# A change to a kernel

A Trainium2 kernel in raw Bass. Each change is traced through the code before it is run; then its result is given, and at the end why.

## The inputs

The reference program's inputs, by name, type and shape:

~~~text
x: float32 [128, 64, 128]
ctx_1024: float32 [128, 64, 128]
mask_1x1xSxS2_ik0: int32 [1, 1, 64, 64]
L0_attn_Wq: float32 [128, 128]
L0_attn_Wk: float32 [128, 128]
L0_attn_Wv: float32 [128, 128]
L0_attn_Wo: float32 [128, 128]
L0_xattn_Wq: float32 [128, 128]
L0_xattn_bq: float32 [128]
L0_xattn_Wk: float32 [128, 128]
L0_xattn_bk: float32 [128]
L0_xattn_Wv: float32 [128, 128]
L0_xattn_bv: float32 [128]
L0_xattn_Wo: float32 [128, 128]
L0_xattn_bo: float32 [128]
L0_ffn_gate_W: float32 [8, 128]
L0_ffn_gate_b: float32 [8]
L0_ffn_wi_W: float32 [512, 128]
L0_ffn_wi_b: float32 [512]
L0_ffn_wo_W: float32 [128, 512]
L0_ffn_wo_b: float32 [128]
L0_ffn_lora_A: float32 [8, 4, 128]
L0_ffn_lora_B: float32 [8, 512, 4]
L1_attn_Wq: float32 [128, 128]
L1_attn_bq: float32 [128]
L1_attn_Wk: float32 [128, 32]
L1_attn_bk: float32 [32]
L1_attn_Wv: float32 [128, 32]
L1_attn_bv: float32 [32]
L1_attn_Wc: float32 [32, 64]
L1_attn_We: float32 [64, 32]
L1_attn_Wo: float32 [128, 128]
L1_attn_bo: float32 [128]
L1_attn_gamma: float32 [128]
L1_attn_beta: float32 [128]
L1_xattn_Wq: float32 [128, 128]
L1_xattn_Wkv: float32 [256, 128]
L1_xattn_Wout: float32 [128, 128]
L1_xattn_lna_g: float32 [128]
L1_xattn_lna_b: float32 [128]
L1_xattn_lnb_g: float32 [8]
L1_xattn_lnb_b: float32 [8]
L1_xattn_Wqh: float32 [8, 8]
L1_xattn_bqh: float32 [8]
L1_xattn_Wkh: float32 [8, 8]
L1_xattn_bkh: float32 [8]
L1_xattn_Wvh: float32 [8, 8]
L1_xattn_bvh: float32 [8]
L1_xattn_theta: float32 []
L1_xattn_threshold: float32 []
L1_xattn_factor: float32 []
L1_xattn_temp: float32 []
L1_ffn_cn_w1: float32 [128, 128]
L1_ffn_cn_b1: float32 [128]
L1_ffn_cn_w2: float32 [128, 64]
L1_ffn_cn_b2: float32 [64]
L1_ffn_cn_w3: float32 [64, 32]
L1_ffn_cn_b3: float32 [32]
L1_ffn_cn_w4: float32 [32, 1]
L1_ffn_cn_b4: float32 [1]
L1_ffn_gc_w1: float32 [128, 64]
L1_ffn_gc_b1: float32 [64]
L1_ffn_gc_w2: float32 [64, 32]
L1_ffn_gc_b2: float32 [32]
L1_ffn_gc_w3: float32 [32, 1]
L1_ffn_gc_b3: float32 [1]
L1_ffn_adaptive_range: float32 [1]
L2_attn_m1_in_w: float32 [512, 128]
L2_attn_m1_conv_w: float32 [256, 4]
L2_attn_m1_conv_b: float32 [256]
L2_attn_m1_xproj_w: float32 [40, 256]
L2_attn_m1_dt_w: float32 [256, 8]
L2_attn_m1_dt_b: float32 [256]
L2_attn_m1_Alog: float32 [256, 16]
L2_attn_m1_D: float32 [256]
L2_attn_m1_out_w: float32 [128, 256]
L2_attn_m2_in_w: float32 [512, 128]
L2_attn_m2_conv_w: float32 [256, 4]
L2_attn_m2_conv_b: float32 [256]
L2_attn_m2_xproj_w: float32 [40, 256]
L2_attn_m2_dt_w: float32 [256, 8]
L2_attn_m2_dt_b: float32 [256]
L2_attn_m2_Alog: float32 [256, 16]
L2_attn_m2_D: float32 [256]
L2_attn_m2_out_w: float32 [128, 256]
L2_attn_norm_g: float32 [128]
L2_attn_norm_b: float32 [128]
L2_attn_ffn_g: float32 [128]
L2_attn_ffn_b: float32 [128]
L2_attn_ff1_w: float32 [512, 128]
L2_attn_ff1_b: float32 [512]
L2_attn_ff2_w: float32 [128, 512]
L2_attn_ff2_b: float32 [128]
L2_xattn_Wq: float32 [128, 512]
L2_xattn_Wk: float32 [128, 512]
L2_xattn_Wv: float32 [128, 512]
L2_xattn_Wo: float32 [512, 128]
L2_xattn_bo: float32 [128]
L2_ffn_w_router: float32 [128]
L2_ffn_W_qkv: float32 [384, 128]
L2_ffn_W_out: float32 [128, 128]
L2_ffn_g1: float32 [128]
L2_ffn_g2: float32 [128]
L2_ffn_W1: float32 [341, 128]
L2_ffn_W2: float32 [341, 128]
L2_ffn_W3: float32 [128, 341]
L3_attn_W_qkv: float32 [128, 4096]
L3_attn_W_out: float32 [2048, 128]
L3_xattn_wq_w: float32 [128, 128]
L3_xattn_wq_b: float32 [128]
L3_xattn_wk_w: float32 [128, 128]
L3_xattn_wk_b: float32 [128]
L3_xattn_wv_w: float32 [128, 128]
L3_xattn_wv_b: float32 [128]
L3_xattn_out_w: float32 [128, 128]
L3_xattn_out_b: float32 [128]
L3_ffn_router_w: float32 [128, 8]
L3_ffn_w1: float32 [8, 128, 256]
L3_ffn_w2: float32 [8, 256, 128]
~~~

## The kernel

This version passes the check below. Parts that the changes do not touch are left out, as marked.

~~~python
import math
from contextlib import ExitStack
import numpy as np
import concourse.bass as bass
from concourse import mybir
from concourse.alu_op_type import AluOpType as ALU
F32 = mybir.dt.float32
BF16 = mybir.dt.bfloat16
I32 = mybir.dt.int32
ACT = mybir.ActivationFunctionType
AX = mybir.AxisListType.X
P = 128
D = 128
S = 64
TPG = 4
GT = TPG * P
# ... lines 17 to 20 left out
        def sb(name, shape, dt=F32):
            return ctx.enter_context(nc.sbuf_tensor(name, shape, dt))
        self.nc, self.NG, self.NT = nc, groups, groups * TPG
        pad = self.NT + 2 * TPG
        self.X = sb("X", [P, pad, D])
        self.Y = sb("Y", [P, pad, D])
# ... lines 27 to 32 left out
        self.ident = sb("ident", [P, P])
# ... lines 34 to 42 left out
    def sb(self, name, shape, dt=F32):
        return self.ctx.enter_context(self.nc.sbuf_tensor(f"{self.name}_{name}", shape, dt))
    def ps(self, name, shape):
        return self.ctx.enter_context(self.nc.psum_tensor(f"{self.name}_{name}", shape, F32))
    def sem(self, name):
        self.sems.append(self.nc.alloc_semaphore(name=f"{self.name}_{name}"))
        return self.sems[-1]
def bc(ap, shape):
    return ap.to_broadcast(shape)
# ... lines 52 to 90 left out
    def __init__(self, C, sc, eps, second=None):
        self.C, self.eps, self.second = C, eps, second
        self.shifted, self.rooted = sc.sem("shifted_var"), sc.sem("rooted_var")
    def dve(self, dve):
        C, nc = self.C, self.C.nc
# ... lines 96 to 120 left out
        self.C, self.eps, self.mean_square = C, eps, mean_square
        self.shifted, self.rooted = sc.sem("shifted_var"), sc.sem("rooted_var")
    def dve(self, dve):
        C, nc = self.C, self.C.nc
# ... lines 125 to 142 left out
NH, HD = 16, 8
# ... lines 144 to 148 left out
def attn16_table(C, name, mode, W, kT_dram=None):
    nc = C.nc
    rope, mask, rank = mode == "rope", mode == "mask", mode == "rank"
    cross = mode in ("ctx", "mask")
    UC = UT * P
# ... lines 154 to 157 left out
        sb, ps, sem = sc.sb, sc.ps, sc.sem
# ... lines 159 to 175 left out
        xn, xnT = sb("xn", [P, UT, D]), sb("xnT", [P, 2, UC])
# ... lines 177 to 204 left out
        out_done, out_read, scaled, begun = sem("out_done"), sem("out_read"), sem("scaled"), sem("begun")
# ... lines 206 to 693 left out
def attn16_linear(C, name, W):
    nc = C.nc
    UC = UT * P
# ... lines 697 to 701 left out
        sb, ps, sem = sc.sb, sc.ps, sc.sem
# ... lines 703 to 706 left out
        both, bv32w = sb("both", [32, D]), sb("bv32w", [32, P])
        wk, wv, bk, bv = sb("wk", [P, D]), sb("wv", [P, D]), sb("bk", [P, 1]), sb("bv", [P, D])
        xn, xnT = sb("xn", [P, 2, UT, D]), sb("xnT", [P, 2, UC])
# ... lines 710 to 727 left out
        out_done, out_read, scaled, begun = sem("out_done"), sem("out_read"), sem("scaled"), sem("begun")
# ... lines 729 to 991 left out
        self.C, self.nc, self.bank, self.src, self.scale, self.shift = C, C.nc, bank, src, scale, shift
        self.xn, self.xnT = sc.sb("xn", [P, TPG, D]), sc.sb("xnT", [P, GT])
# ... lines 994 to 1021 left out
def rows(t, i):
    return t[:, bass.ds(i * TPG, TPG), :]
PAIR = 2 * TPG
# ... lines 1025 to 1031 left out
        loaded, begun = sc.sem("loaded"), sc.sem("begun")
# ... lines 1033 to 1076 left out
def gated_ffn(C, name, W):
# ... lines 1078 to 1080 left out
    NF = len(chunks)
    with ExitStack() as ctx:
        sc = Scope(nc, ctx, name)
        sb, ps, sem = sc.sb, sc.ps, sc.sem
# ... lines 1085 to 1088 left out
        ps_j, ps_o = ps("ps_j", [P, GT]), ps("ps_o", [P, GT])
# ... lines 1090 to 1153 left out
NE = 8
# ... lines 1155 to 1166 left out
def lora_ffn(C, name, W):
    nc = C.nc
    F = W["wi"].shape[1]
    NF = F // P
    R = W["B"].shape[0] // NF
# ... lines 1172 to 1174 left out
        sb, ps, sem = sc.sb, sc.ps, sc.sem
        wi, wo, ga, lb = sb("wi", [P, F]), sb("wo", [P, NF, D]), sb("ga", [P, NE + R]), sb("lb", [P, P])
        gb, wib, wob, falling = sb("gb", [P, NE]), sb("wib", [P, NF]), sb("wob", [P, D]), sb("falling", [P, NE])
        xn, xnT = sb("xn", [P, TPG, D]), sb("xnT", [P, 2, GT])
        logits, onehot = sb("logits", [P, TPG, NE]), sb("onehot", [P, TPG, NE])
        best, place = sb("best", [P, TPG]), sb("place", [P, TPG])
        low, lowT = sb("low", [P, TPG, NF, R]), sb("lowT", [P, GT])
        hid = sb("hid", [P, NF, GT])
        st, mv = sb("st", [P, TPG, 6]), sb("mv", [P, TPG, 2])
        ps_j, ps_o = ps("ps_j", [P, GT]), ps("ps_o", [P, GT])
# ... lines 1185 to 1190 left out
        begun = sem("begun")
# ... lines 1192 to 1275 left out
            def front(j):
                for p in range(TPG):
                    n = j * TPG + p
                    last = nc.vector.tensor_scalar(xn[:, p, :], C.X[:, n, :], C.RS[:, bass.ds(n, 1)],
                                                   C.NM[:, bass.ds(n, 1)], ALU.mult, ALU.add)
                last.then_inc(xn_ready, 1)
# ... lines 1282 to 1306 left out
def topk_ffn(C, name, W):
    nc = C.nc
    F = W["w1"].shape[2]
    NF = F // P
    with ExitStack() as ctx:
        sc = Scope(nc, ctx, name)
        sb, ps, sem = sc.sb, sc.ps, sc.sem
        w1, w2, wr = sb("w1", [P, NE, F]), sb("w2", [P, NE, NF, D]), sb("wr", [P, NE])
        falling = sb("falling", [P, NE])
        prob, rest = sb("prob", [P, TPG, NE]), sb("rest", [P, TPG, NE])
# ... lines 1317 to 1322 left out
        ps_j = ps("ps_j", [P, GT])
# ... lines 1324 to 1433 left out
def attn64(C, name, W, groups_of_heads, q_per_kv, kT_dram=None):
# ... lines 1435 to 1443 left out
    START = [("q", n, 0) for n in range(NJ)] + [("k", n, 0) for n in range(NK)] + [("v", n, 0) for n in range(NV)]
    START += [("q", n, 1) for n in range(2)]
    HALF0 = len(START) // 2
    MID = PER // 2
    PAIRS_ = 2 * HG
    NX = 2 * PAIRS_
    with ExitStack() as ctx:
        sc = Scope(nc, ctx, name)
        sb, ps, sem = sc.sb, sc.ps, sc.sem
# ... lines 1453 to 1457 left out
        xn, xnT = sb("xn", [P, TPG, D]), sb("xnT", [P, 2, GT])
# ... lines 1459 to 1465 left out
        ps_out, ps_j = ps("ps_out", [P, TPG, D]), ps("ps_j", [P, GT])
        spare = [ps_j[:], ps_o[:, 0, :], ps_o[:, 1, :], ps_t[:, 0, :], ps_t[:, 1, :]]
        bank = [ps_j[:]] + [ps_o[:, n, :] for n in range(MID - 1)] + [ps_j[:]] + [ps_t[:, n, :] for n in range(MID - 1)]
# ... lines 1469 to 1475 left out
        out_done, out_read, begun, scaled_rows = sem("out_done"), sem("out_read"), sem("begun"), sem("scaled_rows")
# ... lines 1477 to 1515 left out
            def hold():
                pe.sem_inc(begun, 1)
            def project(kind, n, g, hg, par, gpar, to):
                if kind == "q":
                    last = nc.tensor.matmul(to, wq[:, hg * NJ + n, :], xnT[:, gpar, :], start=True, stop=True)
                elif kind == "k":
                    last = nc.tensor.matmul(to, wk[:, hg * NK + n, :], kvb[:, gpar, :], start=True, stop=True)
                else:
                    for q in range(VSEQ):
                        for half in range(2):
                            last = nc.tensor.matmul(
                                to[HW * half:HW * half + HW, q * NK * HW:(q + 1) * NK * HW],
                                kvb[:, gpar, (n * VSEQ + q) * S:(n * VSEQ + q + 1) * S],
                                wv[:, half, hg * NK * HW:(hg + 1) * NK * HW], start=True, stop=True)
                last.then_inc(proj_done, 1)
# ... lines 1531 to 1660 left out
        def take_chunk(eng, copy, scaled, x, s, k):
            kind, n, ahead = chunks(s)[k]
            eng.wait_ge(proj_done, chunk_count(x, k))
            take(eng, copy, scaled, kind, n, (s // 2 + ahead) % 2, bank[k]).then_inc(taken[k % 2], 1)
        def take_start(eng, copy, scaled, odd):
            for n in range(odd, len(START), 2):
                kind, m, pp = START[n]
# ... lines 1668 to 1738 left out
        def _(dve):
# ... lines 1740 to 1744 left out
            def shift(x, s):
                out = s1[:, s % 2, :, :, :]
                raw = ps_s[:].rearrange("p a (t j k) -> p t a j k", t=UT, k=S)
                halves = out.rearrange("p t (j a) k -> p t a j k", a=2)
# ... lines 1749 to 1806 left out
def coupled_ffn(C, name, W):
    nc = C.nc
    NSET, NPAIR = 4, C.NG // 2
    PT, PC = 2 * TPG, 2 * GT
# ... lines 1811 to 1814 left out
    with ExitStack() as ctx:
        sc = Scope(nc, ctx, name)
        sb, ps, sem = sc.sb, sc.ps, sc.sem
# ... lines 1818 to 1821 left out
        perm, reach, pick = sb("perm", [P, P]), sb("reach", [P, 1]), sb("pick", [P, 2])
# ... lines 1823 to 1825 left out
        xn = sb("xn", [P, 2, PT, D])
# ... lines 1827 to 1829 left out
        bank = ps("bank", [P, NSET, 2, GT])
# ... lines 1831 to 1844 left out
        first = [j // NSET * STEPS + OFFSET[j % NSET] for j in range(NPAIR)]
# ... lines 1846 to 1852 left out
        def _(sp):
            for to, of in loads:
                sp.dma_start(to, of).then_inc(loaded, 16)
        @block.tensor
        def _(pe):
# ... lines 1858 to 1865 left out
            def global_layer(n, to, w, of):
                pe.wait_ge(g_act, n)
                nc.tensor.matmul(to, w, of, start=True, stop=True).then_inc(g_done, 1)
# ... lines 1869 to 1936 left out
        def _(act):
# ... lines 1938 to 1940 left out
            def enter(q, r):
                act.wait_ge(xT_done[q], r + 1)
                nc.scalar.activation(cur[:, q, :], bank[:, q, :, :].rearrange("p e n -> p (e n)"), ACT.Copy).then_inc(cur_ready[q], 1)
            def layer(q, done, l):
                act.wait_ge(l_done[q], done + 1)
                both = bank[:, q, :, :].rearrange("p e n -> p (e n)")
# ... lines 1947 to 1956 left out
            nc.scalar.activation(mean[:], bank[:, NSET - 1, 0, 0:NSEQ], ACT.Copy).then_inc(g_act, 1)
            for t in slots:
# ... lines 1959 to 1964 left out
                if t == 0:
                    act.wait_ge(g_done, 2)
                    nc.scalar.activation(gh0[:], bank[0:S, NSET - 1, 1, 0:NSEQ], ACT.Gelu, bias=gb0[:, 0:1]).then_inc(g_act, 1)
                if t == 1:
                    act.wait_ge(g_done, 3)
                    nc.scalar.activation(gh1[:], bank[0:32, NSET - 1, 0, 0:NSEQ], ACT.Gelu, bias=gb1[:, 0:1]).then_inc(g_act, 1)
                if t == 2:
                    act.wait_ge(g_done, 4)
                    nc.scalar.activation(gain[:], bank[:, NSET - 1, 1, 0:NSEQ], ACT.Tanh, scale=0.5, bias=gb2[:, 0:1]).then_inc(g_act, 1)
        @block.gpsimd
        def _(pool):
            pool.wait_ge(prepared, 1)
            for j in range(NPAIR):
                at = slice(j * PT, (j + 1) * PT)
# ... lines 1979 to 1985 left out
        def _(dve):
# ... lines 1987 to 2010 left out
            def leave(j, q, r):
                dve.wait_ge(back_done[q], r + 1)
                to = C.X[:, j * PT:(j + 1) * PT, :]
                tensor(to, bank[:, q, :, :].rearrange("p e (t d) -> p (e t) d", d=D), to, ALU.add).then_inc(back_read[q], 1)
# ... lines 2015 to 2031 left out
                    ts(gain[:], gain[:], reach7[:, 0:1], 0.1, ALU.mult, ALU.add)
                    dve.drain()
# ... lines 2034 to 2065 stand in the diff
        ps_j, ps_k = ps("ps_j", [P, GT]), ps("ps_k", [P, GT])
        bank = (ps_j, ps_k)
# ... lines 2068 to 2080 stand in the diff
        block = ctx.enter_context(nc.Block())
        loads = [(g, "g"), (be, "be"), (in_w, "in_w"), (taps, "taps"), (conv_b, "conv_b"), (xp, "xp"),
                 (dt_b, "dt_b"), (A, "A"), (Dp, "D"), (out_w, "out_w"), (pick_row, "pick_row")]
# ... lines 2084 to 2087 left out
        both = [P, NHF, GT]
        @block.sync
        def _(sp):
# ... lines 2091 to 2113 stand in the diff
            nc.gpsimd.memset(hT[:], 0.0).then_inc(prepared, 1)
            nc.gpsimd.memset(dBx[:], 0.0).then_inc(dBx_ready, FREE_STATES)
            pool.drain()
            def hold():
                pool.sem_inc(begun, 1)
            def multiply(to, one, other):
                return nc.gpsimd.tensor_tensor(to, one, other, ALU.mult)
            def state(j, s, par, in_prologue=False):
                slot = s // CHUNK % SLOTS
                if s % CHUNK == 0:
                    pool.wait_ge(B_loaded[slot], j * 32 + (s // FREE_STATES * 16 + 16))
# ... lines 2125 to 2132 stand in the diff
                    hold()
                    nc.gpsimd.tensor_tensor(dt[:, par, :, :], x[:], ln[:], ALU.add)
                elif s == 12:
                    pool.wait_ge(excess, j + 1)
                    hold()
                    nc.gpsimd.tensor_tensor(v[:], v[:], e[:], ALU.add)
                    pool.drain()
                elif s == 13:
                    multiply(v[:], v[:], r[:])
                    pool.drain()
                elif s == 14:
# ... lines 2144 to 2150 stand in the diff
            for s in range(AHEAD):
                state(0, s, 0, True)
            with pool.Fori(0, C.NG // 2) as pair:
# ... lines 2154 to 2159 stand in the diff
                        state(i + 1, s, 1 - par)
        @block.tensor
        def _(pe):
            pe.wait_ge(loaded, n_loaded)
            pe.wait_ge(prepared, n_prepared)
            def turn(j):
                pe.wait_ge(xn_ready, j + 1)
                for p in range(TPG):
                    to = ps_j[:, p * P:(p + 1) * P]
                    if first:
                        last = nc.tensor.transpose(to, xn[:, p, :], C.ident[:])
# ... lines 2171 to 2179 stand in the diff
                if step == 1:
                    last.then_inc(xs_done, 1)
            def gate(j, m):
                pe.wait_ge(x_ready, j + 1)
                nc.tensor.matmul(bank[m][:], in_w[:, DI + m * P:DI + (m + 1) * P], hT[:, :, NTAP - 1:], start=True,
                                 stop=True).then_inc(z_done, 1)
# ... lines 2186 to 2220 stand in the diff
                elif s == 7:
# ... lines 2222 to 2262 stand in the diff
        def _(act):
            if first:
                scales.act(act)
            act.wait_ge(loaded, n_loaded)
            nc.scalar.activation(A[:], A[:], ACT.Exp).then_inc(a_ready, 1)
            act.wait_ge(prepared, n_prepared)
            seqs = lambda t: t.rearrange("p (s n) -> p s n", n=S)[:, :, 1:]
            def exponentials():
                nc.scalar.preload_act_table_set("natural_log_exp_and_others")
# ... lines 2272 to 2287 left out
            def state(j, s, par):
                for m in range(NHF):
                    h = 2 * s + m
                    back = 3 if h >= 2 else 2
# ... lines 2292 to 2358 stand in the diff
                    for s in range(AHEAD, NS):
                        state(i, s, par)
# ... lines 2361 to 2370 stand in the diff
                scales.dve(dve)
            nc.vector.memset(mark[:, 0:1], 0.0).then_inc(scaled, 1)
            dve.wait_ge(loaded, n_loaded)
            for k in range(NTAP):
# ... lines 2375 to 2414 stand in the diff
                    weigh(0, s - 1, False)
            with dve.Fori(0, C.NG // 2) as pair:
                for par in range(2):
                    i = pair * 2 + par
# ... lines 2419 to 2425 stand in the diff
                    dve.wait_ge(y_added, i * NS + NS)
                    nc.vector.tensor_tensor(q[:], sz[:, par, :, :], ps_y[:], ALU.mult).then_inc(y_ready, 1)
                    weigh(i + 1, 0)
                    scan(i + 1, 2)
                    weigh(i + 1, 1)
# ... lines 2431 to 2437 stand in the diff
    nc = C.nc
    with ExitStack() as ctx:
        sc = Scope(nc, ctx, name)
        xn, t = sc.sb("xn", [P, 2, PAIR, D]), sc.sb("t", [P, 2, PAIR, D])
# ... lines 2442 to 2469 left out
def gelu_ffn(C, name, W):
    nc = C.nc
    F = W["w1"].shape[1]
    NF = F // P
    with ExitStack() as ctx:
        sc = Scope(nc, ctx, name)
        sb, ps, sem = sc.sb, sc.ps, sc.sem
# ... lines 2477 to 2480 left out
        ps_j, ps_o, ps_h = ps("ps_j", [P, GT]), ps("ps_o", [P, GT]), ps("ps_h", [P, NF, GT])
# ... lines 2482 to 2490 left out
        def _(sp):
            for to, of in loads:
                sp.dma_start(to, of).then_inc(loaded, 16)
# ... lines 2494 to 2540 left out
FT = 16
# ... lines 2542 to 2548 left out
def focus_block(C, name, ctx_rows, W):
    nc = C.nc
    with ExitStack() as ctx:
        sc = Scope(nc, ctx, name)
        sb, ps, sem = sc.sb, sc.ps, sc.sem
# ... lines 2554 to 2601 left out
        sums_in, summed, y_ready, y_done, y_read, x_ready = (
            sem(n) for n in ("sums_in", "summed", "y_ready", "y_done", "y_read", "x_ready"))
        begun = sem("begun")
# ... lines 2605 to 2624 left out
        def _(sp):
            for r in range(4):
                for b in range(2):
                    at = (2 * r + b) * FT
                    sp.dma_start(xr[at:at + FT, :, :], C.X[S * b:S * b + FT, r:C.NT:4, :]).then_inc(rows_in[0], 16)
# ... lines 2630 to 2635 left out
            for r in range(4):
                for b in range(2):
                    at = (2 * r + b) * FT
# ... lines 2639 to 2642 left out
        def _(pe):
# ... lines 2644 to 2678 left out
            def project(ph, n):
                j, it, ch = job(ph, n)
                if it:
                    pe.wait_ge(cur_added, before(ph, n - ph["chunks"] + 1))
                    pe.wait_ge(kv_taken, j - ph["chunks"] + 1)
                elif ph["first"]:
                    pe.wait_ge(e_cur, 16 + ch * 2 + 2)
                    pe.wait_ge(e_vals, 8 + ch + 1)
                else:
                    pe.wait_ge(e_cur, 2 * ch + 2)
                    pe.wait_ge(e_vals, ch + 1)
                nc.tensor.matmul(ps_a[:, 0, :], centred_q[:], cur[ch], start=True, stop=True)
                nc.tensor.matmul(ps_a[:, 1, :], centred_k[:], keys[ch], start=True, stop=True).then_inc(qk_done, 1)
# ... lines 2692 to 2711 left out
            def scores(ph, n):
                j, _, _ = job(ph, n)
                pe.wait_ge(qk_ready, j + 1)
                for t in range(4):
                    for g in range(4):
                        pair = 4 * t + g
# ... lines 2718 to 2743 left out
            def weigh(ph, n):
                j, _, _ = job(ph, n)
                pe.wait_ge(pT_ready, 4 * j + 4)
                for t in range(4):
                    for g in range(4):
                        q = slice(t * P + 32 * g, t * P + 32 * g + 32)
                        for r in range(RG):
                            rr = slice(32 * r, 32 * r + 32)
                            nc.tensor.matmul(ps_a[rr, 0, q], vbd[:, 4 * t + g, r, :, :].rearrange("p h d -> p (h d)"), pT[:, r, q], start=True, stop=True,
                                             skip_group_check=True)
                for r in range(RG):
                    rr = slice(32 * r, 32 * r + 32)
                    last = nc.tensor.matmul(ps_a[rr, 1, :], vmask[:, 0:32], pT[:, r, :], start=True, stop=True)
                last.then_inc(out_done, 1)
# ... lines 2758 to 3038 left out
        def _(dve):
# ... lines 3040 to 3127 left out
            def shift(ph, n):
# ... lines 3129 to 3135 left out
                tt(wide(s1[:, j % 2, :, :]), wide(ps_s[:]), bc(mx[:].unsqueeze(3), [P, RG, 4 * HR, 32]),
                   ALU.subtract).then_inc(scores_read, 1)
# ... lines 3138 to 3228 left out
            for c in range(FCHUNKS):
                chosen(c, 0).then_inc(y_ready, 1)
# ... lines 3231 to 3252 left out
def constants():
# ... lines 3254 to 3277 left out
    bias = np.where(rel <= 0, slopes.astype(np.float32)[:, None, None] * rel, np.float32(-BIG))
    bias = bias.reshape(4, 2, 2, 2, S, S).transpose(0, 2, 1, 3, 4, 5).reshape(32, S, S)
    c["table_a3"] = twice(bias).reshape(P, 4, UH, S)
    perm = np.zeros((P, P), np.float32)
    quarter = np.arange(D // 4)
    for to, of, sign in ((0, 2, 1), (1, 3, -1), (2, 0, -1), (3, 1, 1)):
# ... lines 3284 to 3292 stand in the diff
    base = (200.0 * (10.0 ** (mel / 2595.0) - 1.0) / 1000.0).astype(np.float32)
    c["base"] = base[np.arange(P) % HD // 2].reshape(P, 1)
    head = np.kron(np.eye(NH), np.ones((HD, HD)))
# ... lines 3296 to 3307 left out
def layouts(v):
# ... lines 3309 to 3370 left out
    halves = lambda x: np.ascontiguousarray(x.reshape(NHF, P, -1).transpose(1, 0, 2))
    for d in ("m1", "m2"):
        m = lambda n: v[f"L2_attn_{d}_{n}"]
        a[d + "_in_w"] = np.ascontiguousarray(m("in_w").T)
        a[d + "_taps"] = np.ascontiguousarray(np.broadcast_to(m("conv_w").T[None], (P, NTAP, DI)))
# ... lines 3376 to 3384 stand in the diff
    a["m3_b1"], a["m3_b2"] = np.ascontiguousarray(v["L2_attn_ff1_b"].reshape(-1, P).T), row("L2_attn_ff2_b")
    a["m3_g"], a["m3_be"] = col("L2_attn_ffn_g"), col("L2_attn_ffn_b")
# ... lines 3387 to 3405 left out
def pick(A, prefix, /, **names):
    return {k: A[n if n in A else prefix + n][:] for k, n in names.items()}
def blocks(C, A):
# ... lines 3409 to 3429 left out
    def l1_ffn():
        names = [f"{k}{n}" for k, m in (("w", 4), ("b", 4), ("gw", 3), ("gb", 3)) for n in range(m)]
        coupled_ffn(C, "f1", pick(A, "f1_", perm="perm", reach="reach", pick="pick_mean", **{n: n for n in names}))
# ... lines 3433 to 3440 stand in the diff
        attn64(C, "c2", pick(A, "c2_", wq="wq", wk="wk", wv="wv", wo="wo", bo="bo"), 1, 1, A["ctxT"])
    def l3_attn():
# ... lines 3443 to 3449 left out
        C = Core(nc, ctx, groups)
# ... lines 3451 to 3455 left out
def kernel(**inputs):
# ... lines 3457 to 3461 left out
    A = {k[3:]: nc.dram_tensor(k, a.shape, mybir.dt.from_np(a.dtype), kind="ExternalInput").ap() for k, a in arrays.items()}
# ... lines 3463 to 3467 left out
~~~

## The check

Each version is built for the chip and then run in the instruction-level simulator with its race detector on. The run must end, and the outputs must be finite and agree with the reference within bounds. A version can fail by a data race, a semaphore race, a deadlock, NaN or inf, wrong values, a read of memory that it has not written, or a refusal by the build. The simulator fills memory that was never written with NaN and refuses most reads of bytes that still belong to an earlier tile. The race detector takes semaphore waits and drains, with what follows from them, as order. Queue order serves between TensorE's matmuls and transposes, except in the row-tile case below; on another engine it does not order a compute instruction's write after an earlier compute instruction's read, whatever the distance. It also counts as data races, when nothing orders them, two engines on one PSUM bank and 32-partition quadrant, reads included; two matmuls from different row tiles of one tiling mode into one bank and quadrant; and two Pool instructions in which different Q7 cores both read or both write the same 16 partitions, the cores being counted from each operand's start partition. A wait on an engine's compute instruction covers its earlier compute instructions. Most reads of SBUF or PSUM bytes last written under another tensor's name are refused, padding included.

## Change 1, to the kernel above

~~~diff
--- before.py
+++ after.py
@@ -2034,32 +2034,37 @@
 DI, NS, NTAP, DTR = 256, 16, 4, 8
 NHF = DI // P
 PADW = S + NTAP - 1
-def mamba(C, name, W, first, B_rows):
+def mamba(C, name, W, first, BC_rows, part_rows):
     nc = C.nc
     AHEAD = 3
     SLOTS, CHUNK, BX, HS = 4, 2, 4, 4
+    POOL_WEIGHS = (4, 9)
+    DVE_WEIGHS = [s for s in range(NS) if s not in POOL_WEIGHS]
+    NDW, NPW = len(DVE_WEIGHS), len(POOL_WEIGHS)
+    SKIPPED, SPLIT, PIECE = 6, 8, NS * GT // P
     FREE_HALVES, FREE_STATES, FREE_ROWS = 3, SLOTS * CHUNK, 1
     with ExitStack() as ctx:
         sc = Scope(nc, ctx, name)
         sb, ps, sem = sc.sb, sc.ps, sc.sem
         g, be = sb("g", [P, 1]), sb("be", [P, 1])
         in_w, taps = sb("in_w", [P, 2 * DI]), sb("taps", [P, NTAP, DI])
-        conv_b, xp = sb("conv_b", [P, NHF]), sb("xp", [P, NHF, P])
+        conv_b, xp = sb("conv_b", [P, NHF]), sb("xp", [P, NHF, 64])
         dt_w, dt_b = sb("dt_w", [P, DI]), sb("dt_b", [P, NHF])
         A, Dp = sb("A", [P, NHF, NS]), sb("Dp", [P, NHF])
         diagD, out_w = sb("diagD", [P, NHF, P]), sb("out_w", [P, NHF, D])
-        pick_row = sb("pick_row", [P, 2 * NS])
+        pick_row = sb("pick_row", [P, NS])
         sel = sb("sel", [P, NS, P], BF16)
         flip = sb("flip", [P, P])
-        xn, mark = sb("xn", [P, TPG, D]), sb("mark", [P, 4])
+        xn, mark = sb("xn", [P, TPG, D]), sb("mark", [P, 5])
         hT = sb("hT", [P, SPG, PADW])
         xs, sz = sb("xs", [P, 2, NHF, GT]), sb("sz", [P, 2, NHF, GT])
         low = sb("low", [P, GT])
         parts = sb("parts", [P, 2, GT], BF16)
+        piece, rest, split = sb("piece", [P, PIECE]), sb("rest", [P, PIECE]), sb("split", [P, 3, PIECE], BF16)
         x, e, r, v, ln = (sb(n, [P, NHF, GT]) for n in ("x", "e", "r", "v", "ln"))
         q = e
-        dt, dtx = sb("dt", [P, 2, NHF, GT]), sb("dtx", [P, 2, NHF, GT])
-        Bs = sb("Bs", [P, SLOTS, CHUNK, GT])
+        dt, dtx = sb("dt", [P, 2, NHF, GT]), sb("dtx", [P, NHF, GT])
+        Bs, Cs = sb("Bs", [P, SLOTS, CHUNK, GT]), sb("Cs", [P, NPW, GT])
         dBx = sb("dBx", [P, BX, NHF, GT])
         hs, yc = sb("hs", [P, HS, NHF, GT]), sb("yc", [P, 2, NHF, GT])
         ps_dA, ps_C, ps_y = ps("ps_dA", [P, 3, GT]), ps("ps_C", [P, GT]), ps("ps_y", [P, NHF, GT])
@@ -2068,13 +2073,15 @@
         loaded, prepared, a_ready = sem("loaded"), sem("prepared"), sem("a_ready")
         xn_ready, xT_done, hT_ready = sem("xn_ready"), sem("xT_done"), sem("hT_ready")
         xs_done, z_done, xs_ready, z_ready = sem("xs_done"), sem("z_done"), sem("xs_ready"), sem("z_ready")
-        dbl_done, high_ready, parts_ready = sem("dbl_done"), sem("high_ready"), sem("parts_ready")
+        dbl_done, piece_loaded, split_ready = sem("dbl_done"), sem("piece_loaded"), sem("split_ready")
+        split_stored, parts_loaded, Cs_loaded = sem("split_stored"), sem("parts_loaded"), sem("Cs_loaded")
         dt_done, x_ready, excess, Y_ready = sem("dt_done"), sem("x_ready"), sem("excess"), sem("Y_ready")
         ln_ready = sem("ln_ready")
         dt_ready = sem("dt_ready")
-        B_low, B_stored, dBx_ready, C_done = sem("B_low"), sem("B_stored"), sem("dBx_ready"), sem("C_done")
+        rows_low, rows_stored, dBx_ready, C_done = sem("rows_low"), sem("rows_stored"), sem("dBx_ready"), sem("C_done")
         B_loaded = [sem(f"B_loaded{n}") for n in range(SLOTS)]
         decay, scanned, yc_ready, y_added = sem("decay"), sem("scanned"), sem("yc_ready"), sem("y_added")
+        hs_weighed = sem("hs_weighed")
         y_ready, out_done, out_read = sem("y_ready"), sem("out_done"), sem("out_read")
         begun, scaled = sem("begun"), sem("scaled")
         scales = NormScales(C, sc, 1e-5, 1e-5) if first else None
@@ -2091,23 +2098,39 @@
             for to, k in loads:
                 sp.dma_start(to[:], W[k]).then_inc(loaded, 16)
             sp.dma_start(dt_w[rank_rows, :], W["dt_w"]).then_inc(loaded, 16)
-            def store_B(j, par):
-                sp.wait_ge(B_low, j + 1)
-                sp.dma_start(B_rows[par], low[0:NS, :]).then_inc(B_stored, 16)
-                sp.wait_ge(B_stored, j * 16 + 16)
+            def store_rows(j, par):
+                sp.wait_ge(rows_low, j + 1)
+                sp.dma_start(BC_rows[par], low[0:2 * NS, :]).then_inc(rows_stored, 16)
+                sp.wait_ge(rows_stored, j * 16 + 16)
                 sp.sem_inc(begun, 1)
+                sp.dma_start(piece[:], BC_rows[par, NS:2 * NS, :].rearrange("s (q t) -> (s q) t", t=PIECE)).then_inc(piece_loaded, 16)
+            def load_parts(j, par):
+                sp.wait_ge(split_ready, j + 1)
+                sp.dma_start(part_rows[par].rearrange("k (p t) -> p k t", t=PIECE), split[:]).then_inc(split_stored, 16)
+                sp.wait_ge(split_stored, j * 16 + 16)
+                sp.sem_inc(begun, 1)
+                sp.dma_start(parts[0:3 * NS, par, :], part_rows[par].rearrange("k (s t) -> (k s) t", t=GT)).then_inc(parts_loaded, 16)
             def spread_B(j, par, c):
                 sp.wait_ge(dBx_ready, j * NS + CHUNK * c + CHUNK)
-                rows_ = B_rows[par, CHUNK * c:CHUNK * c + CHUNK, :]
+                rows_ = BC_rows[par, CHUNK * c:CHUNK * c + CHUNK, :]
                 sp.dma_start(Bs[:, c % SLOTS, :, :], bc(rows_.unsqueeze(0), [P, CHUNK, GT])).then_inc(B_loaded[c % SLOTS], 16)
+            def spread_Cs(j, par):
+                sp.wait_ge(hs_weighed, j * NPW + NPW)
+                for k, s in enumerate(POOL_WEIGHS):
+                    sp.dma_start(Cs[:, k, :], bc(BC_rows[par, NS + s:NS + s + 1, :], [P, GT])).then_inc(Cs_loaded, 16)
             with sp.Fori(0, C.NG // 2) as pair:
                 for par in range(2):
-                    store_B(pair * 2 + par, par)
+                    store_rows(pair * 2 + par, par)
                     for c in range(NS // CHUNK):
+                        if c == 2:
+                            load_parts(pair * 2 + par, par)
+                        if c == 3:
+                            spread_Cs(pair * 2 + par, par)
                         spread_B(pair * 2 + par, par, c)
-            store_B(C.NG, 0)
+            store_rows(C.NG, 0)
             for c in range((AHEAD + CHUNK - 1) // CHUNK):
                 spread_B(C.NG, 0, c)
+            load_parts(C.NG, 0)
         n_prepared = 2
         @block.gpsimd
         def _(pool):
@@ -2125,8 +2148,14 @@
                 if s >= BX or not in_prologue:
                     pool.wait_ge(scanned, j * (2 * NS) + (2 * s - 2 * BX + 2 + FREE_HALVES))
                 hold()
-                multiply(dBx[:, s % BX, :, :], dtx[:, par, :, :],
+                multiply(dBx[:, s % BX, :, :], dtx[:],
                          bc(Bs[:, slot, s % CHUNK, :].unsqueeze(1), both)).then_inc(dBx_ready, 1)
+            def weigh(j, s):
+                k = POOL_WEIGHS.index(s)
+                pool.wait_ge(scanned, j * (2 * NS) + (2 * s + NHF + FREE_HALVES))
+                pool.wait_ge(Cs_loaded, j * (16 * NPW) + 16 * NPW)
+                hold()
+                multiply(hs[:, s % HS, :, :], hs[:, s % HS, :, :], bc(Cs[:, k, :].unsqueeze(1), both)).then_inc(hs_weighed, 1)
             def front(j, s, par):
                 if s == 11:
                     pool.wait_ge(ln_ready, j + 1)
@@ -2144,7 +2173,8 @@
                     nc.gpsimd.tensor_tensor(dt[:, par, :, :], dt[:, par, :, :], v[:], ALU.add).then_inc(dt_ready, 1)
                     pool.drain()
                 elif s == 15:
-                    multiply(dtx[:, par, :, :], dt[:, par, :, :], xs[:, par, :, :])
+                    pool.drain()
+                    multiply(dtx[:], dt[:, par, :, :], xs[:, par, :, :])
                     pool.drain()
             for s in range(11, 16):
                 front(0, s, 0)
@@ -2154,6 +2184,8 @@
                 for par in range(2):
                     i = pair * 2 + par
                     for s in range(AHEAD, NS):
+                        if s - BX in POOL_WEIGHS:
+                            weigh(i, s - BX)
                         state(i, s, par)
                         front(i + 1, s, 1 - par)
                     for s in range(AHEAD):
@@ -2171,9 +2203,11 @@
                     else:
                         last = nc.tensor.matmul(to, xn[:, p, :], flip[:], start=True, stop=True)
                 last.then_inc(xT_done, 1)
-            def convolve(j, m, step):
+            def convolve(j, m, step, behind=True):
                 if m == 0 and step == 0:
                     pe.wait_ge(hT_ready, j + 1)
+                if m == 1 and step == 0 and behind:
+                    pe.wait_ge(z_ready, j * NHF)
                 for k in (2 * step, 2 * step + 1):
                     last = nc.tensor.matmul(bank[m][:], taps[:, k, m * P:(m + 1) * P], hT[:, :, k:k + S],
                                             start=k == 0, stop=k == NTAP - 1)
@@ -2186,35 +2220,53 @@
             def low_products(j, par):
                 pe.wait_ge(xs_ready, j * NHF + 2)
                 for m in range(NHF):
-                    last = nc.tensor.matmul(ps_j[:], xp[:, m, :], xs[:, par, m, :], start=m == 0, stop=m == NHF - 1)
+                    last = nc.tensor.matmul(ps_k[0:64, :], xp[:, m, :], xs[:, par, m, :], start=m == 0, stop=m == NHF - 1)
                 last.then_inc(dbl_done, 1)
             def step_sizes(j, in_loop):
-                pe.wait_ge(parts_ready, j + 1)
+                pe.wait_ge(rows_low, j + 1)
                 if in_loop:
                     pe.wait_ge(out_read, j)
                 for m in range(NHF):
                     last = nc.tensor.matmul(bank[m][:], dt_w[rank_rows, m * P:(m + 1) * P], low[rank_rows, :], start=True,
                                             stop=True)
                 last.then_inc(dt_done, 1)
-            def spread_C(s, par):
-                nc.tensor.matmul(ps_C[:], sel[:, s, :], parts[:, par, :], start=True, stop=True).then_inc(C_done, 1)
+            def spread_C(j, s, par):
+                if s == 0:
+                    pe.wait_ge(parts_loaded, j * 16 + 16)
+                nc.tensor.matmul(ps_C[:], sel[0:3 * NS, s, :], parts[0:3 * NS, par, :], start=True, stop=True).then_inc(C_done, 1)
             def skip(par):
                 for m in range(NHF):
                     nc.tensor.matmul(ps_y[:, m, :], diagD[:, m, :], xs[:, par, m, :], start=False, stop=False)
             def project(i):
                 pe.wait_ge(y_ready, i + 2)
-                pe.wait_ge(xs_ready, i * NHF + 6)
+                pe.wait_ge(xs_ready, i * NHF + 5)
                 for p in range(TPG):
                     for m in range(NHF):
-                        last = nc.tensor.matmul(ps_k[:, p * D:(p + 1) * D], q[:, m, p * P:(p + 1) * P], out_w[:, m, :],
+                        last = nc.tensor.matmul(ps_j[:, p * D:(p + 1) * D], q[:, m, p * P:(p + 1) * P], out_w[:, m, :],
                                                 start=m == 0, stop=m == NHF - 1)
                 last.then_inc(out_done, 1)
-            def add_state(s):
+            def add(of, s):
                 for m in range(NHF):
-                    last = nc.tensor.matmul(ps_y[:, m, :], C.ident[:], yc[:, s % 2, m, :], start=s == 0, stop=s == NS - 1)
+                    last = nc.tensor.matmul(ps_y[:, m, :], C.ident[:], of[:, m, :], start=s == 0, stop=s == NS - 1)
                 last.then_inc(y_added, 1)
+            def step(j, s, par, between=None):
+                if s in POOL_WEIGHS:
+                    pe.wait_ge(hs_weighed, j * NPW + (POOL_WEIGHS.index(s) + 1 + NPW))
+                    add(hs[:, s % HS, :, :], s)
+                    return
+                rank = DVE_WEIGHS.index(s)
+                pe.wait_ge(yc_ready, j * NDW + (rank + 1 + FREE_ROWS))
+                if rank + 1 < NDW:
+                    spread_C(j, DVE_WEIGHS[rank + 1], par)
+                else:
+                    spread_C(j + 1, 0, 1 - par)
+                if between is not None:
+                    between()
+                add(yc[:, rank % 2, :, :], s)
             def front(j, s, par, in_loop):
-                if s == 1:
+                if s == 0:
+                    convolve(j, 1, 1)
+                elif s == 2:
                     low_products(j, par)
                 elif s == 4:
                     step_sizes(j, in_loop)
@@ -2222,41 +2274,31 @@
                     gate(j, 0)
                     gate(j, 1)
                 elif s == 10:
-                    pe.wait_ge(z_ready, j * NHF + 2)
+                    pe.wait_ge(z_ready, j * NHF + 1)
                     turn(j + 1)
-                elif 11 <= s < 15:
-                    convolve(j + 1, (s - 11) // 2, (s - 11) % 2)
+                elif 12 <= s < 15:
+                    convolve(j + 1, (s - 12) // 2, (s - 12) % 2)
             turn(0)
             for m in range(NHF):
-                for step in range(2):
-                    convolve(0, m, step)
-            for s in range(NS):
+                for half in range(2):
+                    convolve(0, m, half, False)
+            for s in range(1, NS):
                 front(0, s, 0, False)
-            spread_C(0, 0)
+            spread_C(0, 0, 0)
             for s in range(AHEAD):
                 front(1, s, 1, False)
-                pe.wait_ge(yc_ready, s + 1 + FREE_ROWS)
-                spread_C(s + 1, 0)
-                add_state(s)
+                step(0, s, 0)
             with pe.Fori(0, C.NG // 2) as pair:
                 for par in range(2):
                     i = pair * 2 + par
                     for s in range(AHEAD, NS):
-                        to = (s + 1) % NS
-                        its = par if to == s + 1 else 1 - par
                         front(i + 1, s, 1 - par, True)
-                        if s == 6:
+                        if s == SKIPPED:
                             skip(par)
-                        pe.wait_ge(yc_ready, i * NS + (s + 1 + FREE_ROWS))
-                        spread_C(to, its)
-                        add_state(s)
+                        step(i, s, par)
                     for s in range(AHEAD):
                         front(i + 2, s, par, True)
-                        pe.wait_ge(yc_ready, i * NS + (NS + s + 1 + FREE_ROWS))
-                        spread_C(s + 1, 1 - par)
-                        if s == 0:
-                            project(i)
-                        add_state(s)
+                        step(i + 1, s, 1 - par, (lambda: project(i)) if s == 0 else None)
             for m in range(NHF):
                 nc.tensor.matmul(ps_y[:, m, :], C.ident[:], yc[:, (AHEAD - 1) % 2, m, :], start=False, stop=True)
         @block.scalar
@@ -2292,67 +2334,72 @@
                     act.wait_ge(scanned, j * (2 * NS) + (h - back + 1 + FREE_HALVES))
                     nc.scalar.activation(seqs(ps_dA[:, h % 3, :]), seqs(dt[:, par, m, :]), ACT.Exp,
                                          scale=A[:, m, s:s + 1]).then_inc(decay, 1)
-            def activate(j, par, in_loop):
-                if in_loop:
-                    act.wait_ge(y_added, j * NS - 2 * NS + 7)
-                for m in range(NHF):
-                    act.wait_ge(xs_done, j * NHF + m + 1)
-                    nc.scalar.activation(xs[:, par, m, :], bank[m][:], ACT.Silu,
-                                         bias=conv_b[:, m:m + 1]).then_inc(xs_ready, 1)
+            def activate(j, m, par, in_loop):
+                if m == 0 and in_loop:
+                    act.wait_ge(y_added, j * NS - 2 * NS + (SKIPPED + 1))
+                act.wait_ge(xs_done, j * NHF + m + 1)
+                nc.scalar.activation(xs[:, par, m, :], bank[m][:], ACT.Silu, bias=conv_b[:, m:m + 1]).then_inc(xs_ready, 1)
+                exponentials()
+            def gate(j, m, par, in_loop):
+                if m == 0 and in_loop:
+                    act.wait_ge(y_ready, j)
+                act.wait_ge(z_done, j * NHF + m + 1)
+                nc.scalar.activation(sz[:, par, m, :], bank[m][:], ACT.Silu).then_inc(z_ready, 1)
+                exponentials()
             def front(j, s, par, in_loop):
-                if s == 3:
-                    act.wait_ge(dbl_done, j + 1)
-                    if in_loop:
-                        act.wait_ge(B_stored, j * 16)
-                    nc.scalar.activation(low[0:64, :], ps_j[0:64, :], ACT.Copy).then_inc(B_low, 1)
-                    nc.scalar.activation(parts[:, par, :], ps_j[:], ACT.Copy).then_inc(high_ready, 1)
+                if s == 0:
+                    activate(j, 0, par, in_loop)
+                elif s == 3:
+                    activate(j, 1, par, in_loop)
                 elif s == 4 and in_loop:
                     act.wait_ge(xT_done, j + 1)
                     normalise(j + 1)
-                elif s == 6:
+                elif s == 5:
+                    act.wait_ge(dbl_done, j + 1)
+                    if in_loop:
+                        act.wait_ge(rows_stored, j * 16)
+                    nc.scalar.activation(low[0:64, :], ps_k[0:64, :], ACT.Copy).then_inc(rows_low, 1)
+                elif s == 7:
                     act.wait_ge(dt_done, j + 1)
                     for m in range(NHF):
                         nc.scalar.activation(e[:, m, :], bank[m][:], ACT.Abs, bias=dt_b[:, m:m + 1])
-                elif s == 7:
+                elif s == 8:
                     act.drain()
                     for m in range(NHF):
                         last = nc.scalar.activation(x[:, m, :], bank[m][:], ACT.Relu, bias=dt_b[:, m:m + 1])
                     last.then_inc(x_ready, 1)
                     nc.scalar.activation(e[:], e[:], ACT.Exp, scale=-1.0)
-                elif s == 8:
+                elif s == 9:
                     act.drain()
                     nc.scalar.activation(v[:], e[:], ACT.Identity, bias=1.0)
                     act.drain()
                     nc.scalar.activation(ln[:], v[:], ACT.Ln).then_inc(ln_ready, 1)
                 elif s == 10:
-                    if in_loop:
-                        act.wait_ge(y_ready, j)
-                    for m in range(NHF):
-                        act.wait_ge(z_done, j * NHF + m + 1)
-                        nc.scalar.activation(sz[:, par, m, :], bank[m][:], ACT.Silu).then_inc(z_ready, 1)
-                    exponentials()
-                elif s == 9:
                     act.drain()
                     nc.scalar.activation(v[:], v[:], ACT.Identity, scale=-1.0, bias=1.0)
                     nc.scalar.activation(r[:], ln[:], ACT.Exp, scale=-1.0).then_inc(excess, 1)
-                elif s == 12:
+                elif s == 11:
+                    gate(j, 0, par, in_loop)
+                elif s == 13:
                     copy_rows(j + 1)
-                elif s == 14 and first and in_loop:
+                elif s == 14:
+                    gate(j, 1, par, in_loop)
+                elif s == 15 and first and in_loop:
                     first_norm(j - 1)
             act.wait_ge(scaled, 1)
             normalise(0)
             act.wait_ge(xT_done, 1)
             normalise(1)
             copy_rows(0)
-            activate(0, 0, False)
-            exponentials()
-            for s in range(AHEAD, NS):
+            activate(0, 0, 0, False)
+            activate(0, 1, 0, False)
+            for s in range(AHEAD + 1, NS):
                 front(0, s, 0, False)
             act.wait_ge(dt_ready, 1)
-            for s in range(AHEAD):
+            state(0, 0, 0)
+            front(1, 0, 1, False)
+            for s in range(1, AHEAD):
                 state(0, s, 0)
-            activate(1, 1, False)
-            exponentials()
             with act.Fori(0, C.NG // 2) as pair:
                 for par in range(2):
                     i = pair * 2 + par
@@ -2361,10 +2408,10 @@
                         front(i + 1, s, 1 - par, True)
                     act.wait_ge(dt_ready, i + 2)
                     state(i + 1, 0, 1 - par)
-                    activate(i + 2, par, True)
-                    exponentials()
+                    front(i + 2, 0, par, True)
                     for s in range(1, AHEAD):
                         state(i + 1, s, 1 - par)
+            front(C.NG + 1, AHEAD, 1, True)
         @block.vector
         def _(dve):
             if first:
@@ -2375,40 +2422,50 @@
                 nc.vector.tensor_tensor(taps[:, k, :], taps[:, k, :], in_w[:, 0:DI], ALU.mult)
             for m in range(NHF):
                 nc.vector.tensor_scalar(diagD[:, m, :], C.ident[:], Dp[:, m:m + 1], None, ALU.mult)
-            nc.vector.tensor_copy(sel[:], bc(pick_row[:, NS:].unsqueeze(2), [P, NS, P]))
+            nc.vector.tensor_copy(sel[:], bc(pick_row[:].unsqueeze(2), [P, NS, P]))
             nc.vector.memset(mark[:, 1:2], 0.0).then_inc(out_read, 1)
             nc.vector.memset(mark[:, 2:3], 0.0).then_inc(y_ready, 1)
             nc.vector.memset(ps_dA[:], 0.0).then_inc(scanned, FREE_HALVES)
             nc.vector.memset(mark[:, 3:4], 0.0).then_inc(yc_ready, FREE_ROWS)
+            nc.vector.memset(mark[:, 4:5], 0.0).then_inc(hs_weighed, NPW)
             dve.wait_ge(a_ready, 1)
             nc.vector.tensor_scalar(A[:], A[:], -1.0, None, ALU.mult).then_inc(prepared, 1)
             dve.drain()
-            def front(j, s, par):
-                if s == 3:
-                    dve.wait_ge(high_ready, j + 1)
-                    nc.vector.tensor_tensor(low[64:128, :], ps_j[64:128, :], parts[64:128, par, :], ALU.subtract)
-                    dve.drain()
-                    nc.vector.tensor_copy(parts[64:128, par, :], low[64:128, :])
-                    dve.drain()
-                    nc.vector.tensor_tensor(low[96:128, :], low[96:128, :], parts[96:128, par, :], ALU.subtract)
-                    dve.drain()
-                    nc.vector.tensor_copy(parts[96:128, par, :], low[96:128, :]).then_inc(parts_ready, 1)
+            def split_rows(j):
+                dve.wait_ge(piece_loaded, j * 16 + 16)
+                nc.vector.tensor_copy(split[:, 0, :], piece[:])
+                dve.drain()
+                nc.vector.tensor_tensor(rest[:], piece[:], split[:, 0, :], ALU.subtract)
+                dve.drain()
+                nc.vector.tensor_copy(split[:, 1, :], rest[:])
+                dve.drain()
+                nc.vector.tensor_tensor(rest[:], rest[:], split[:, 1, :], ALU.subtract)
+                dve.drain()
+                nc.vector.tensor_copy(split[:, 2, :], rest[:]).then_inc(split_ready, 1)
             def scan(j, s, in_prologue=False):
                 if s >= HS or not in_prologue:
-                    dve.wait_ge(yc_ready, j * NS + (s - HS + 1 + FREE_ROWS))
+                    weighed = (s - HS) % NS
+                    back = 1 if s < HS else 0
+                    if weighed in POOL_WEIGHS:
+                        dve.wait_ge(y_added, j * NS + (weighed + 1 - back * NS))
+                    else:
+                        dve.wait_ge(yc_ready, j * NDW + (DVE_WEIGHS.index(weighed) + 1 - back * NDW + FREE_ROWS))
                 dve.wait_ge(dBx_ready, j * NS + (s + 1 + FREE_STATES))
                 for m in range(NHF):
                     dve.wait_ge(decay, j * (2 * NS) + (2 * s + m + 1))
                     nc.vector.tensor_tensor_scan(hs[:, s % HS, m, :], ps_dA[:, (2 * s + m) % 3, :], dBx[:, s % BX, m, :], 0.0,
                                                  ALU.mult, ALU.add).then_inc(scanned, 1)
             def weigh(j, s, wait_free=True):
+                if s in POOL_WEIGHS:
+                    return
+                rank = DVE_WEIGHS.index(s)
                 dve.wait_ge(scanned, j * (2 * NS) + (2 * s + NHF + FREE_HALVES))
                 if wait_free:
-                    dve.wait_ge(y_added, j * NS + (s - 1))
-                dve.wait_ge(C_done, j * NS + (s + 1))
-                nc.vector.tensor_tensor(yc[:, s % 2, :, :], hs[:, s % HS, :, :], bc(ps_C[:].unsqueeze(1), both),
+                    dve.wait_ge(y_added, j * NS + (DVE_WEIGHS[rank - 2] + 1 - (NS if rank < 2 else 0)))
+                dve.wait_ge(C_done, j * NDW + (rank + 1))
+                nc.vector.tensor_tensor(yc[:, rank % 2, :, :], hs[:, s % HS, :, :], bc(ps_C[:].unsqueeze(1), both),
                                         ALU.mult).then_inc(yc_ready, 1)
-            front(0, 3, 0)
+            split_rows(0)
             for s in range(AHEAD):
                 scan(0, s, True)
                 if s:
@@ -2419,7 +2476,8 @@
                     for s in range(AHEAD, NS):
                         scan(i, s)
                         weigh(i, s - 1)
-                        front(i + 1, s, 1 - par)
+                        if s == SPLIT:
+                            split_rows(i + 1)
                     scan(i + 1, 0)
                     weigh(i, NS - 1)
                     scan(i + 1, 1)
@@ -2431,7 +2489,7 @@
                     dve.wait_ge(out_done, i + 1)
                     if first:
                         dve.wait_ge(Y_ready, i + 1)
-                    nc.vector.tensor_tensor(rows(C.Y, i), ps_k[:].rearrange("p (t d) -> p t d", d=D), rows(C.Y, i),
+                    nc.vector.tensor_tensor(rows(C.Y, i), ps_j[:].rearrange("p (t d) -> p t d", d=D), rows(C.Y, i),
                                             ALU.add).then_inc(out_read, 1)
             weigh(C.NG, AHEAD - 1)
 def mamba_join(C, name):
@@ -3284,9 +3342,9 @@
         perm[of * 32 + quarter, to * 32 + quarter] = sign
     c["perm"] = perm
     c["pick_mean"] = (row[:, None] // S == np.arange(2)[None, :]).astype(np.float32) / S
-    pick_row = np.zeros((P, 2 * NS), np.float32)
-    for part in (0, 64, 96):
-        pick_row[part + np.arange(2 * NS), np.arange(2 * NS)] = 1
+    pick_row = np.zeros((P, NS), np.float32)
+    for part in range(3):
+        pick_row[part * NS + np.arange(NS), np.arange(NS)] = 1
     c["pick_row"] = pick_row
     c["flip"] = np.kron(np.eye(2, dtype=np.float32), np.eye(S, dtype=np.float32)[::-1]).astype(np.float32)
     mel = np.linspace(0.0, 2595.0 * np.log10(1.0 + 4000.0 / 200.0), PAIRS)
@@ -3376,9 +3434,8 @@
         a[d + "_conv_b"], a[d + "_dt_b"], a[d + "_D"] = (halves(m(n))[:, :, 0].copy() for n in ("conv_b", "dt_b", "D"))
         low = np.zeros((DI, P), np.float32)
         low[:, 32:32 + DTR] = m("xproj_w")[:DTR].T
-        for at in (0, 64, 96):
-            low[:, at:at + 2 * NS] = m("xproj_w")[DTR:].T
-        a[d + "_xp"], a[d + "_out_w"] = halves(low), halves(m("out_w").T)
+        low[:, 0:2 * NS] = m("xproj_w")[DTR:].T
+        a[d + "_xp"], a[d + "_out_w"] = halves(low[:, :64]), halves(m("out_w").T)
         a[d + "_dt_w"], a[d + "_A"] = np.ascontiguousarray(m("dt_w").T), halves(m("Alog"))
         a[d + "_g"], a[d + "_be"] = col("L2_attn_norm_g"), col("L2_attn_norm_b")
     a["m3_w1"], a["m3_w2"] = t("L2_attn_ff1_w"), t("L2_attn_ff2_w")
@@ -3433,8 +3490,9 @@
     def l2_attn():
         names = ("in_w", "taps", "conv_b", "xp", "dt_w", "dt_b", "A", "D", "out_w", "pick_row", "flip", "g", "be")
         for d in ("m1", "m2"):
-            B_rows = C.nc.dram_tensor(d + "_B_rows", (2, NS, GT), F32, kind="Internal").ap()
-            mamba(C, d, pick(A, d + "_", **{n: n for n in names}), d == "m1", B_rows)
+            BC_rows = C.nc.dram_tensor(d + "_BC_rows", (2, 2 * NS, GT), F32, kind="Internal").ap()
+            part_rows = C.nc.dram_tensor(d + "_part_rows", (2, 3, NS * GT), BF16, kind="Internal").ap()
+            mamba(C, d, pick(A, d + "_", **{n: n for n in names}), d == "m1", BC_rows, part_rows)
         mamba_join(C, "mj")
         gelu_ffn(C, "m3", pick(A, "m3_", w1="w1", w2="w2", b1="b1", b2="b2", g="g", be="be"))
     def l2_xattn():
~~~

### Trace

1. Hunks in order.
- Setup: NDW=14, NPW=2, PIECE=16·512/128=64. `xp` narrows to 64 columns, `dtx` becomes single, `pick_row` narrows. New: `piece`, `rest`, `split`, `Cs`, and six semaphores.
- SP: `store_rows`, `load_parts`, `spread_Cs`.
- Pool: `weigh` of states 4 and 9 in place in `hs`; a drain before the `dtx` write.
- PE: `low_products` moves to `ps_k[0:64]` and `project` to `ps_j`; `convolve` of m=1 is delayed; `step` and `add` are new.
- ACT: `activate` and `gate` are split per half, and the stages are renumbered.
- DVE: `split_rows`, `yc` slot by rank, new counts.
- Host: `pick_row` and `xp` layouts, and DRAM tensors of 2·32·512 fp32 and 2·3·8192 bf16.

2. Do the values still mean the same? `low[:, 0:2 * NS]` puts B in rows 0-15 and C in rows 16-31, with the rank rows from 32. `piece` takes rows 16-31 as (s q)=128 by 64. `split` goes out as k, then p·64+t, and returns as row k·16+s with 512 columns. `pick_row[part * NS + s, s] = 1` sums the three bf16 parts of C row s. Partitions 48-127 of `parts` are never written, and `parts[0:3 * NS, ...]` never reads them. The values agree.

3. Operands. `sel` and `parts` are both bf16 with K=48. The Pool `weigh` touches SBUF only, from partition 0. The new Vector ops are SBUF only. `bc(BC_rows[par, NS + s:NS + s + 1, :], [P, GT])` is a DRAM broadcast matching `Cs[:, k, :]`. SBUF changes by +4096 (`Cs`) −4096 (`dtx`) −512 −64 +4 +896 = +324 bytes. The full total is not printed.

4. Bank `ps_j` for block j=i+1. `step_sizes` waits `out_read` ≥ j: 1 from the memset plus i reads, so `project(i-1)` has been read. `gate(j,0)` waits `x_ready`, which stands on the last Relu, after both Abs reads. `turn(j+1)` waits `z_ready` ≥ 2j+1, the m=0 read. `convolve(j+1,0,0)` waits `hT_ready`. `project(i)` waits `xs_ready` ≥ 2i+5, and number 2i+5 is `activate(i+2,0)`. Each writer follows the last reader.

5. Bank `ps_k`. `convolve(j+1,1,0)` waits `z_ready` ≥ 2(j+1), the m=1 gate read of block j. Its second half is at s=0 of the next front, with no `ps_k` write between. `low_products` waits `xs_ready` for both halves, and `step_sizes` waits `rows_low`, the ACT read of `ps_k[0:64]`. No two engines meet in the bank.

6. `ps_C` and `yc`. Weigh ranks 0..13 give C_done 14j+rank+1. `step(i,3)` issues C for state 5 and `step(i,8)` for state 10; steps 4 and 9 leave `ps_C` alone. Each spread follows `yc_ready` for the previous rank. For the `yc` slot, rank 0 waits `y_added` ≥ 16j−1, state 14 of the previous block; rank 5 (state 6) waits 16j+4, state 3. NDW is even, so the parity holds across blocks.

7. Can `hs` be overwritten early? `scan(i,8)` reuses slot 0: weighed=4, wait `y_added` ≥ 16i+5, which follows `hs_weighed` and the PE read. `scan(i,13)` waits 16i+10. For s=0, weighed=12 is rank 10, wait 14j−2, that is 14j−3 real weighs, exactly rank 10 of block j−1. The Pool's read and write are inside that chain.

8. `dtx` with one buffer. `front(i+1,15)` comes after `state(i,15)` on the Pool. Queue order does not order that write behind the reads, but the new `pool.drain()` does, and the drain after it covers the reads by `state(i+1,0)`.

9. SP buffers. `spread_Cs(j)` waits `hs_weighed` ≥ 2j+2: 2 from the memset, 2j real, so block j−1 is done with `Cs`. At j=0 the memset alone meets it, and the first Pool increment follows a `scanned` wait, hence that memset. Two DMAs share `Cs_loaded`, and the wait is for all 32. The Trainium skill's DMA page warns that partial completions of a further DMA can fill a count; the next pair is issued only after both Pool weighs, so that cannot happen here. `piece` is rewritten after `split_ready`; `split` after SP's `split_stored` wait, which precedes the next `piece` load; `parts[par]` after `split_rows(j)`, behind the `C_done` of state 15 of block j−2. `BC_rows[par]` is rewritten after all `dBx_ready` of block j−2 and after both `Cs` loads were consumed.

10. Does `rest` race on Vector? Each RAW or WAR has a `dve.drain()` between, and the next block's first `rest` write follows a drain too.

11. Prologue progress. PE runs `low_products(0)` on `xs_ready` 2, `step_sizes(0)` on `rows_low` 1, then `turn(1)` on `z_ready` 1; ACT gives `gate(0,0)` at 11, `copy_rows(1)` at 13 and `gate(0,1)` at 14, which meets `convolve(1,1,0)`. `spread_C(0,0,0)` needs `parts_loaded` 16 ← `split_rows(0)` ← `store_rows(0)`. ACT's `front(1,0)` needs `xs_done` 3, which PE gives before `spread_C`.

12. Middle trip, possible cycles. PE at front 2 waits for ACT's `activate(j,1)` at s=3; ACT's `state(i,3)` needs scan 2 half 0, whose preceding weigh 0 needs only the C issued in step 15 of the block before. PE at 4 waits `rows_low` at ACT 5, needing scan 4 half 0, behind weigh 3 only after it. Step 4 needs the Pool before state 8; the Pool's state 7 needs scan 3. DVE `split_rows` at s=8 needs SP past `spread_B(i,7)`, which needs dBx state 7, issued earlier. Scan 13 needs Pool weigh 9 before state 13; the Pool's front 12 needs `excess` at ACT 10, which needs scan 9 half 0. PE at 14 needs `z_ready` from ACT 14, needing scan 13 half 0, already reachable. No cycle closes.

13. SP ahead. `load_parts(j)` sits after `spread_B(j,1)`, which waits dBx through state 11 of block i; `split_rows(j)` comes at s=8. `spread_C(j,0)` is wanted only in step 15. `spread_B(j,2)` is wanted at state 4 of j.

14. Last trip. PE issues `low_products(NG+1)`, waiting `xs_ready` 2(NG+1)+2. The added `front(C.NG + 1, AHEAD, 1, True)` on ACT supplies it. SP's trailing `load_parts(C.NG, 0)` supplies `spread_C(NG,0)`. The closing matmul reads `yc` slot 0, which is rank 2, already waited for.

15. ACT buffers. `low` is rewritten after `rows_stored` ≥ 16j and the prior `dt_done`. `xs[par]` m=0 waits `y_added` 16i+7, behind `skip`. The Pool's read of `xs` precedes the `dt_ready` that ACT waited on. `q = e` is rewritten at stage 7 behind `dt_done`, which follows `project`. Each Silu is followed by `exponentials()`. The bodies of `copy_rows` and `normalise` are not printed.

16. Weighing. No race, cycle or wrong count was found. The riskiest new access is the Pool's in-place write of `hs` against the scan that reuses the slot, closed by `dve.wait_ge(y_added, j * NS + (weighed + 1 - back * NS))`. The forecast is a pass, with residual risk in the unseen space total and the detector's view of the DMA chains.

Verdict before the run: it passes the check (chance of passing: 85 in 100).

### Result

The version passed the check. It also gave the right result on a Trainium2 chip.

## Why change 1 passed

A near version deadlocked:

~~~text
DeadlockException: Deadlock detected!
simulate(): machine quiescent with 13 timeline(s) still parked — deadlock:
  The program has branches, so an instruction said to be still to come may never run.
  Core 0: PE is stuck at I-17904 (Matmult, kernel.py:2223): m1_xs_ready (Sem108) is 35 and must be >= 36. Everything found on this core that adds to it has run; ACT I-18592 (Activation, kernel.py:2341) is the last in program order.
[cut]
~~~

From that version to this one:

~~~diff
--- before.py
+++ after.py
@@ -2412,4 +2412,5 @@
                     for s in range(1, AHEAD):
                         state(i + 1, s, 1 - par)
+            front(C.NG + 1, AHEAD, 1, True)
         @block.vector
         def _(dve):
~~~

The easiest place to break is the end of the loops. In its last trip PE still runs `front(i + 2, s, par, True)`, so `low_products` runs for block NG+1 and waits `pe.wait_ge(xs_ready, j * NHF + 2)`. ACT now splits `activate` in two. Half 0 of block i+2 is issued near the end of the pass for block i (a trip of the loop makes two passes, one per `par`), by `front(i + 2, 0, par, True)`. Half 1 comes only at s=3 of the following pass, and after the last pass there is none. The line `front(C.NG + 1, AHEAD, 1, True)` issues that half.

The near version lacks only this line. Its message shows `m1_xs_ready` at 35 where 36 is needed. With j = NG+1, 2j+2 = 36 gives j = 17 and NG = 16. The half 0 activation of block 17 is increment 2·17+1 = 35, and number 36 has no instruction to make it.

The added call cannot itself wait for ever. It needs `xs_done` 2·17+2 = 36, which `convolve(j, 1, 1)` gives at PE's s=0, ahead of `low_products` at s=2. The rule comes from the code and the message: every wait in a loop's run-ahead tail must have its increments issued even when no further trip runs.

The trace in hindsight. The forecast was right, and step 14 decided it: it pairs the last `low_products(NG+1)` with the added ACT call, exactly the near version's fault.

One step is false in a detail. Step 12 says weigh 0 "needs only the C issued in step 15 of the block before". `weigh` also waits `scanned`, and `y_added` at 16i−1, as step 6 itself has it. PE's step 14 of the previous block gives that count, so no cycle follows.

Step 15 left `copy_rows` and `normalise` unseen, and step 3 left the SBUF total open. The result settles that the build has space and that the detector accepts the DMA chains, for the schedule run.

To carry over. When a stage of a software-pipelined loop is split so that part of it moves into the next trip, count each engine's increments and waits after the last trip, and check that the epilogue issues the part that no further trip will run.
